# A change to a kernel

A Trainium2 kernel in Tile for eight cores. Each change is traced through the code before it is run; then its result is given, and at the end why.

## The inputs

From the reference program:

~~~python
kernel_name = 'mk_cond_resid_d2_seqx_r4_2562d1'
~~~

The reference program's inputs, by name, type and shape, before any split over the cores:

~~~text
x: bfloat16 [64, 64, 512]
cond_2048: bfloat16 [64, 512]
L0_cond_W_ih: bfloat16 [512, 1536]
L0_cond_W_hh: bfloat16 [512, 1536]
L0_cond_b_ih: bfloat16 [1536]
L0_cond_b_hh: bfloat16 [1536]
L1_cond_ada_w: bfloat16 [512, 3072]
L1_cond_ada_b: bfloat16 [3072]
L1_cond_qkv_w: bfloat16 [512, 6144]
L1_cond_qkv_b: bfloat16 [6144]
L1_cond_out_w: bfloat16 [2048, 512]
L1_cond_out_b: bfloat16 [512]
L1_cond_ffn_w1: bfloat16 [512, 2048]
L1_cond_ffn_b1: bfloat16 [2048]
L1_cond_ffn_w2: bfloat16 [2048, 512]
L1_cond_ffn_b2: bfloat16 [512]
~~~

## The kernel

This version passes the check below.

~~~python
from contextlib import ExitStack
import concourse.bass as bass
import concourse.tile as tile
from concourse import mybir
from concourse.masks import make_identity
F32 = mybir.dt.float32
BF16 = mybir.dt.bfloat16
AF = mybir.ActivationFunctionType
ALU = mybir.AluOpType
AX = mybir.AxisListType
def input_shard_spec():
    ax = ("core_a", "core_b", "hbm")
    return {"x": (ax, None, None), "cond_2048": (ax, None)}
def kernel(tc, ins, outs):
    nc = tc.nc
    P = 128
    x, cond = ins["x"], ins["cond_2048"]
    out = outs[0]
    pe, dve, act, pool_e = nc.tensor, nc.vector, nc.scalar, nc.gpsimd
    with ExitStack() as es:
        es.enter_context(tc.block(schedule_with_timeline_sim=True))
        cp = es.enter_context(tc.sbuf_pool(name="const", bufs=1))
        pf = es.enter_context(tc.psum_pool(name="psf", bufs=2))
        qp = es.enter_context(tc.sbuf_pool(name="qk", bufs=1))
        lnp = es.enter_context(tc.sbuf_pool(name="lnp", bufs=2))
        gru_es = ExitStack()
        gp = gru_es.enter_context(tc.sbuf_pool(name="gru", bufs=1))
        sp = gru_es.enter_context(tc.sbuf_pool(name="st", bufs=2))
        wes = ExitStack()
        wp = wes.enter_context(tc.sbuf_pool(name="qkvw", bufs=1, side="right"))
        pw_es = ExitStack()
        pw = pw_es.enter_context(tc.psum_pool(name="psw", bufs=5))
        warm = cp.tile([P, 4], F32, name="warm")
        pool_e.memset(warm[:, 0:1], 0.0)
        act.activation(warm[:, 1:2], warm[:, 0:1], AF.Sigmoid)
        condt = cp.tile([8, 512], BF16, name="condt")
        braw = cp.tile([24, P], BF16, name="braw")
        braw2 = cp.tile([96, P], BF16, name="braw2")
        xt = [gp.tile([P, 512], BF16, name=f"xt{c}") for c in range(4)]
        def xload(c, eng):
            eng.dma_start(out=xt[c][:], in_=x[:, 16 * c:16 * c + 16, :])
        xload(0, nc.sync)
        for r0, nm in ((0, "L0_cond_b_ih"), (12, "L0_cond_b_hh")):
            nc.scalar.dma_start(out=braw[r0:r0 + 12, :], in_=ins[nm].rearrange("(a p) -> a p", p=P))
        nc.gpsimd.dma_start(out=condt[:], in_=cond[:, :])
        wih = gp.tile([P, 4, 1536], BF16, name="wih")
        whh = gp.tile([P, 4, 1536], BF16, name="whh")
        def wload(dst, name, eng=nc.sync, cols=None):
            v = ins[name].rearrange("(k p) n -> p k n", p=P)
            for k in range(dst.shape[1]):
                eng.dma_start(out=dst[:, k, :], in_=v[:, k, :] if cols is None else v[:, k, cols])
        def gload(dst, name, gates):
            v = ins[name].rearrange("(k p) n -> p k n", p=P)
            for g in gates:
                nc.sync.dma_start(out=dst[:, :, g * 512:g * 512 + 512], in_=v[:, :, g * 512:g * 512 + 512])
        gload(wih, "L0_cond_W_ih", (0, 1, 2))
        gload(whh, "L0_cond_W_hh", (0, 2, 1))
        xload(1, nc.sync)
        adaw = [sp.tile([P, 4, 512], BF16, name="adaw") for _ in range(2)]
        for i in range(2):
            wload(adaw[i], "L1_cond_ada_w", cols=slice(i * 512, (i + 1) * 512))
        r0 = 0
        for nm, n in (("L1_cond_ada_b", 24), ("L1_cond_qkv_b", 48), ("L1_cond_out_b", 4), ("L1_cond_ffn_b1", 16),
                      ("L1_cond_ffn_b2", 4)):
            nc.sync.dma_start(out=braw2[r0:r0 + n, :], in_=ins[nm].rearrange("(a p) -> a p", p=P))
            r0 += n
        qkvw = wp.tile([P, 4, 6144], BF16, name="qkvw")
        qkv_v = ins["L1_cond_qkv_w"].rearrange("(k p) n -> p k n", p=P)
        def qkvload(c0, n):
            for k in range(4):
                nc.sync.dma_start(out=qkvw[:, k, c0:c0 + n], in_=qkv_v[:, k, c0:c0 + n])
        xload(2, nc.sync)
        qkvload(0, 4096)
        xload(3, nc.sync)
        qkvload(4096, 2048)
        ow = cp.tile([P, 16, 512], BF16, name="ow")
        ow_v = ins["L1_cond_out_w"].rearrange("(k p) n -> p k n", p=P)
        for i in range(4):
            nc.sync.dma_start(out=ow[:, 4 * i:4 * i + 4, :], in_=ow_v[:, 4 * i:4 * i + 4, :])
        ident = cp.tile([P, P], BF16, name="ident")
        make_identity(nc, ident[:])
        ones = cp.tile([P, P], BF16, name="ones")
        pool_e.memset(ones[:], 1.0 / 512)
        onef = cp.tile([P, P], BF16, name="onef")
        pool_e.memset(onef[:], 1.0)
        mhalf = cp.tile([P, 2], F32, name="mhalf")
        pool_e.memset(mhalf[:], -0.5)
        def ftile(shape, dt=F32):
            return pf.tile(shape, dt, name="f")
        heat = gp.tile([P, 512], BF16, name="heat")
        dve.memset(heat[:], 0.0)
        for _ in range(2):
            ps = ftile([P, 512])
            for j in range(5):
                pe.matmul(ps[:], lhsT=heat[:, 0:P], rhs=heat[:], start=True, stop=True)
        xT = cp.tile([P, 4, 8, 64], BF16, name="xT")
        def xtrans(c, ftile=ftile):
            pt = ftile([P, 4, 8, 16], BF16)
            for k in range(4):
                pe.transpose(pt[:, k].rearrange("p b t -> p (b t)"), xt[c][:, k * P:(k + 1) * P], ident[:])
            (act.copy if c % 2 else dve.tensor_copy)(xT[:, :, :, 16 * c:16 * c + 16], pt[:])
        xtrans(0)
        bias = cp.tile([P, 24], F32, name="bias")
        pt = ftile([P, 24], BF16)
        pe.transpose(pt[:], braw[:], ident[:24, :24])
        dve.tensor_copy(bias[:], pt[:])
        bsum = cp.tile([P, 12], F32, name="bsum")
        dve.tensor_add(bsum[:, 0:8], bias[:, 0:8], bias[:, 12:20])
        dve.tensor_copy(bsum[:, 8:12], bias[:, 8:12])
        H = [sp.tile([P, 2, 8, 3], BF16, name=f"H{i}", bufs=4) for i in range(2)]
        condT = cp.tile([P, 4, 8], BF16, name="condT")
        pt = ftile([P, 4, 8], BF16)
        for k in range(4):
            pe.transpose(pt[:, k], condt[:, k * P:(k + 1) * P], ident[:8, :8])
        for i in range(2):
            dve.tensor_copy(H[i][:, :, :, 2], pt[:, 2 * i:2 * i + 2])
        dve.tensor_copy(condT[:], pt[:])
        GR = [gp.tile([P, 64, 2, 8], BF16, name=f"GR{i}") for i in range(2)]
        GN = [gp.tile([P, 64, 32], BF16, name=f"GN{i}") for i in range(2)]
        GZ = [gp.tile([P, 64, 2, 8], BF16, name=f"GZ{i}") for i in range(2)]
        for i in range(2):
            for j in range(2):
                pool_e.tensor_copy(GN[i][:, :, 16 * j:16 * j + 16:2],
                                   bias[:, 20 + 2 * i + j:21 + 2 * i + j].unsqueeze(2).to_broadcast([P, 64, 8]))
        def wtile(shape, dt=F32):
            return pw.tile(shape, dt, name="w")
        def gi(t0, nt, ftile=ftile):
            ts = slice(t0, t0 + nt)
            for g2 in range(6):
                ps = ftile([P, 2, 8, nt])
                for j in range(2):
                    g = 2 * g2 + j
                    for k in range(4):
                        pe.matmul(ps[:, j], lhsT=wih[:, k, g * P:(g + 1) * P], rhs=xT[:, k, :, ts],
                                  start=(k == 0), stop=(k == 3))
                i = g2 % 2
                if g2 < 2:
                    d = GR[i][:, ts]
                elif g2 < 4:
                    d = GZ[i][:, ts]
                else:
                    d = GN[i][:, ts, 1:32:2].rearrange("p t (j b) -> p t j b", j=2)
                if i == 0:
                    dve.tensor_add(d.rearrange("p t j b -> p j b t"), ps[:],
                                   bsum[:, 2 * g2:2 * g2 + 2].unsqueeze(2).unsqueeze(3).to_broadcast([P, 2, 8, nt]))
                else:
                    for j in range(2):
                        act.activation(d[:, :, j].rearrange("p t b -> p b t"), ps[:, j], AF.Identity,
                                       bias=bsum[:, 2 * g2 + j:2 * g2 + j + 1])
        D0r = [[gp.tile([P, 16, 2], F32, name=f"D0r{i}{h}") for i in range(2)] for h in range(2)]
        D0z = [[gp.tile([P, 16, 3], F32, name=f"D0z{i}{h}") for i in range(2)] for h in range(2)]
        D1 = [[gp.tile([P, 16, 3], F32, name=f"D1{i}{h}") for i in range(2)] for h in range(2)]
        for h_ in range(2):
            for i in range(2):
                pool_e.memset(D0r[h_][i][:], 0.0)
                pool_e.memset(D0z[h_][i][:], 0.0)
                pool_e.memset(D0z[h_][i][:, :, 1], -1.0)
        def keep(i, t, h):
            pool_e.tensor_copy(D1[i][t % 2][:, :, 0:3:2], h.unsqueeze(3).to_broadcast([P, 2, 8, 2]).rearrange("p k b c -> p (k b) c"))
        for i in range(2):
            keep(i, 0, H[i][:, :, :, 2])
        y = cp.tile([P, 4, 8, 64], BF16, name="y")
        def fl(ap):
            return ap.rearrange("p a b -> p (a b)")
        REP = 4
        acc = {}
        GATES = (("R", 16, 8, GR), ("N", 32, 4, GN), ("Z", 16, 8, GZ))
        def step(t, H):
            hk = [H[k // 2][:, k % 2, :, 2].unsqueeze(1).to_broadcast([P, REP, 8]) for k in range(4)]
            for nm, w, n, src in GATES:
                if t % n == 0:
                    acc[nm] = [pp.tile([P, REP, n, w], F32, name=f"{nm}{i}") for i in range(2)]
                    for i in range(2):
                        pe.matmul(acc[nm][i][:, 0], lhsT=ident[:], rhs=src[i][:, t:t + n], start=True, stop=False,
                                  skip_group_check=True)
            R, N, Z = (acc[nm] for nm in "RNZ")
            tr, tn = t % 8, t % 4
            def mm(i, gate, ks):
                for j in range(2):
                    g = gate * 4 + 2 * i + j
                    if gate == 0:
                        o = R[i][:, :, tr, 8 * j:8 * j + 8]
                    elif gate == 2:
                        o = N[i][:, :, tn, 16 * j:16 * j + 16:2]
                    else:
                        o = Z[i][:, :, tr, 8 * j:8 * j + 8]
                    for k in ks:
                        pe.matmul(o, lhsT=whh[:, k, g * P:(g + 1) * P], rhs=hk[k], start=False, stop=(k == 3),
                                  skip_group_check=True)
            for gate in (0, 2, 1):
                mm(0, gate, (0, 1))
            mm(0, 0, (2, 3))
            mm(0, 2, (2, 3))
            mm(1, 0, (0, 1, 2, 3))
            mm(0, 1, (2, 3))
            mm(1, 2, (0, 1, 2, 3))
            mm(1, 1, (0, 1, 2, 3))
            Hn = []
            for i in range(2):
                dr, dz = D0r[i][t % 2], D0z[i][t % 2]
                S = sp.tile([P, 32], F32, name=f"S{i}")
                d1 = D1[i][t % 2]
                act.activation(dr[:, :, 1], R[i][:, 0, tr], AF.Sigmoid)
                dve.tensor_tensor_scan(S[:], fl(dr[:]), N[i][:, 0, tn], 0.0, ALU.mult, ALU.add)
                act.activation(dz[:, :, 2], Z[i][:, 0, tr], AF.Sigmoid, scale=-1.0)
                act.activation(d1[:, :, 1], S[:, 1:32:2], AF.Tanh)
                h_ = sp.tile([P, 2, 8, 3], BF16, name=f"H{i}", bufs=4)
                dve.tensor_tensor_scan(h_[:].rearrange("p k b c -> p (k b c)"), fl(dz[:]), fl(d1[:]), 0.0, ALU.mult, ALU.add)
                Hn.append(h_)
            for i in range(2):
                keep(i, t + 1, Hn[i][:, :, :, 2])
            for i in range(2):
                pool_e.tensor_add(y[:, 2 * i:2 * i + 2, :, t], xT[:, 2 * i:2 * i + 2, :, t], Hn[i][:, :, :, 2])
            return Hn
        B_ADA, B_QKV, B_OUT, B_F1, B_F2 = 0, 24, 72, 76, 92
        bias2 = cp.tile([P, 96], F32, name="bias2")
        biasb = cp.tile([P, 96], BF16, name="biasb")
        def bias_load():
            pt = ftile([P, 96], BF16)
            pe.transpose(pt[:], braw2[:], ident[:96, :96])
            dve.tensor_copy(bias2[:], pt[:])
            pool_e.tensor_copy(biasb[:], bias2[:])
        ada = cp.tile([P, 24, 8], F32, name="ada")
        class Fill:
            n = 0
            tags = None
        def atile(shape, dt=F32):
            Fill.n += 1
            return qtile(shape, dt) if Fill.tags and Fill.n % 3 else ftile(shape, dt)
        def ada_rows(i0, i1):
            for i in range(i0, i1):
                ps = atile([P, 4, 8])
                for j in range(4):
                    for k in range(4):
                        pe.matmul(ps[:, j], lhsT=adaw[i][:, k, j * P:(j + 1) * P], rhs=condT[:, k],
                                  start=(k == 0), stop=(k == 3))
                dve.scalar_tensor_tensor(
                    ada[:, 4 * i:4 * i + 4, :], ps[:], 1.0 if i in (1, 4) else 0.0,
                    bias2[:, B_ADA + 4 * i:B_ADA + 4 * i + 4].unsqueeze(2).to_broadcast([P, 4, 8]), ALU.add, ALU.add)
        def layernorm(src, dst, i_sh, b0, nb, nt, pool, fast, ftile=ftile):
            n = nb * nt
            kw = max(1, 256 // n)
            ps = ftile([P, nb, nt])
            for k in range(4):
                pe.matmul(ps[:], lhsT=ones[:], rhs=src[:, k], start=(k == 0), stop=(k == 3))
            yc = pool.tile([P, 4, nb, nt], BF16, name="yc")
            sq = pool.tile([P, 4, nb, nt], BF16, name="sq")
            eng = dve if fast else pool_e
            for k in range(0, 4, kw):
                kr = slice(k, k + kw)
                dve.tensor_sub(yc[:, kr], src[:, kr], ps[:].unsqueeze(1).to_broadcast([P, kw, nb, nt]))
                if nt == 64:
                    act.activation(sq[:, kr], yc[:, kr], AF.Square)
                else:
                    eng.tensor_mul(sq[:, kr], yc[:, kr], yc[:, kr])
            yield
            m = (n + P - 1) // P
            p_ = min(n, P)
            ps2 = ftile([p_, m])
            for j in range(m):
                for k in range(4):
                    pe.matmul(ps2[:, j:j + 1], lhsT=sq[:, k].rearrange("p b t -> p (b t)")[:, j * p_:(j + 1) * p_],
                              rhs=ones[:, 0:1], start=(k == 0), stop=(k == 3))
            ve = pool.tile([p_, m], F32, name="ve")
            dve.tensor_scalar(ve[:], ps2[:], 1e-6, None, op0=ALU.add)
            rs = pool.tile([p_, m], F32, name="rs")
            pool_e.tensor_tensor(rs[:], ve[:], mhalf[:p_, 0:m], op=ALU.pow)
            dg = pool.tile([p_, m, p_], BF16, name="dg")
            for j in range(m):
                dve.tensor_scalar(dg[:, j], ident[:p_, :p_], rs[:, j:j + 1], None, op0=ALU.mult)
            yield
            ps3 = ftile([P, nb, nt])
            pf3 = ps3[:].rearrange("p b t -> p (b t)")
            for j in range(m):
                pe.matmul(pf3[:, j * p_:(j + 1) * p_], lhsT=onef[:p_, :], rhs=dg[:, j], start=True, stop=True)
            for k in range(0, 4, kw):
                kr = slice(k, k + kw)
                def mod(i_):
                    return ada[:, 4 * i_ + k:4 * i_ + k + kw, b0:b0 + nb].unsqueeze(3).to_broadcast([P, kw, nb, nt])
                dve.tensor_mul(yc[:, kr], yc[:, kr], ps3[:].unsqueeze(1).to_broadcast([P, kw, nb, nt]))
                e2 = eng if k < 3 else pool_e
                e2.tensor_mul(yc[:, kr], yc[:, kr], mod(i_sh + 1))
                e2.tensor_add(dst[:, kr], yc[:, kr], mod(i_sh))
        x1 = cp.tile([P, 4, 8, 64], BF16, name="x1")
        q = qp.tile([P, 16, 8, 64], BF16, name="q", offset=0)
        kk = qp.tile([P, 16, 8, 64], BF16, name="kk", offset=16384)
        V = [cp.tile([P, 2048], BF16, name=f"V{i}") for i in range(4)]
        def x1ts(t0, nt):
            return x1[:, :, :, t0:t0 + nt]
        def ln1(t0, nt, fast=False):
            return layernorm(y[:, :, :, t0:t0 + nt], x1ts(t0, nt), 0, 0, 8, nt, lnp, fast)
        def qkproj(t0, nt, heads):
            ts = slice(t0, t0 + nt)
            x1v = x1ts(t0, nt)
            hw = 256 // (8 * nt)
            for h0 in heads[::hw]:
                for isk in range(2):
                    ps = atile([P, hw, 8, nt])
                    for j in range(hw):
                        c = (16 * isk + h0 + j) * P
                        for k in range(4):
                            pe.matmul(ps[:, j], lhsT=qkvw[:, k, c:c + P], rhs=x1v[:, k], start=(k == 0), stop=(k == 3))
                    if isk:
                        act.copy(kk[:, h0:h0 + hw, :, ts], ps[:])
                    else:
                        dve.tensor_add(q[:, h0:h0 + hw, :, ts], ps[:],
                                       bias2[:, B_QKV + h0:B_QKV + h0 + hw].unsqueeze(2).unsqueeze(3)
                                       .to_broadcast([P, hw, 8, nt]))
        def vproj(i, n):
            ps = ftile([P, 512])
            for k in range(4):
                pe.matmul(ps[:], lhsT=x1[:, k, 2 * i:2 * i + 2, :].rearrange("p b t -> p (b t)"),
                          rhs=qkvw[:, k, 4096 + n * 512:4096 + (n + 1) * 512], start=(k == 0), stop=(k == 3))
            act.copy(V[i][:, n * 512:(n + 1) * 512], ps[:])
        gi(0, 16, wtile)
        for c in ():
            xtrans(c, wtile)
            gi(16 * c, 16, wtile)
        pw_es.close()
        pp = gru_es.enter_context(tc.psum_pool(name="ps", bufs=1, reuse_waits="tile"))
        for c in range(4):
            for t in range(16 * c, 16 * c + 16):
                H = step(t, H)
            if c < 3:
                xtrans(c + 1)
                gi(16 * c + 16, 16)
        bias_load()
        ada_rows(0, 2)
        for _ in ln1(0, 8):
            pass
        def weave(ln, parts):
            for f in parts:
                next(ln, None)
                f()
            for _ in ln:
                pass
        for i in range(2, 5):
            adaw.append(wih[:, :, (i - 2) * 512:(i - 1) * 512])
        adaw.append(sp.tile([P, 4, 512], BF16, name="adaw")[:])
        for i in range(2, 6):
            wload(adaw[i], "L1_cond_ada_w", cols=slice(i * 512, (i + 1) * 512))
        qkproj(0, 8, range(0, 8))
        weave(ln1(8, 8), [lambda h=h: qkproj(0, 8, range(h, h + 4)) for h in (8, 12)])
        qkproj(8, 8, range(0, 8))
        weave(ln1(16, 16), [lambda h=h: qkproj(8, 8, range(h, h + 4)) for h in (8, 12)])
        qkproj(16, 16, range(0, 10))
        weave(ln1(32, 16), [lambda h=h: qkproj(16, 16, range(h, h + 2)) for h in (10, 12, 14)])
        qkproj(32, 16, range(0, 8))
        ada_rows(2, 6)
        obias = cp.tile([P, 4], F32, name="obias")
        pso = ftile([P, 4])
        for d in range(4):
            for h in range(16):
                pe.matmul(pso[:, d:d + 1], lhsT=ow[:, h, d * P:(d + 1) * P], rhs=biasb[:, B_QKV + 32 + h:B_QKV + 33 + h],
                          start=(h == 0), stop=(h == 15))
        dve.tensor_add(obias[:], pso[:], bias2[:, B_OUT:B_OUT + 4])
        act.activation(warm[:, 2:3], H[1][:, 0, 0:1, 2], AF.Exp)
        gru_es.close()
        tp = es.enter_context(tc.sbuf_pool(name="tail", bufs=1, reuse_waits="tile"))
        every = {(b, 0): qp.tile([64 if b > 3 else P, 8, 512], BF16, name=f"every{b}", offset=8192 * i)
                 for i, b in enumerate((0, 2))}
        for b in (4, 5, 6):
            every[b, 0] = qp.tile([64, 8, 512], BF16, name=f"every{b}", offset=8192 * (b - 2))
        for h in range(2):
            every[7, 256 * h] = qp.tile([64, 8, 256], BF16, name=f"every7{h}", offset=8192 * 5 + 4096 * h)
        t2 = es.enter_context(tc.sbuf_pool(name="tail2", bufs=2, reuse_waits="tile"))
        pq = es.enter_context(tc.psum_pool(name="pst", bufs=1, reuse_waits="tile"))
        def qtile(shape, dt=F32):
            return pq.tile(shape, dt, name="o", bufs=4)
        def ttile(shape, dt=BF16):
            return pq.tile(shape, dt, name="t")
        def ltile(shape, dt=F32):
            return pq.tile(shape, dt, name="l")
        Fill.tags = True
        weave(ln1(48, 8), [lambda h=h: qkproj(32, 16, range(h, h + 2)) for h in (8, 10, 12)])
        weave(ln1(56, 8, True), [lambda: (qkproj(32, 16, range(14, 16)), qkproj(48, 8, range(0, 4))),
                                 lambda: qkproj(48, 8, range(4, 12)), lambda: qkproj(48, 8, range(12, 16))])
        PT = [tp.tile([P, 8, 2, 128], BF16, name=f"PT{g}") for g in range(2)]
        Pns = {}
        def softmax(g, hq):
            S = qtile([P, 2, 4, 64])
            for x2 in range(2):
                for b4 in range(4):
                    for h2 in range(2):
                        h = (hq * 2 + x2) * 2 + h2
                        pe.matmul(S[h2 * 64:(h2 + 1) * 64, x2, b4, :], lhsT=q[:, h, 4 * g + b4, :],
                                  rhs=kk[:, h, 4 * g + b4, :], start=True, stop=True)
            Sv = S[:].rearrange("p x b s -> p (x b) s")
            mx = t2.tile([P, 8], F32, name="mx")
            dve.tensor_reduce(mx[:], Sv, AX.X, ALU.max)
            sx = t2.tile([P, 8, 64], F32, name="sx")
            dve.tensor_sub(sx[:], Sv, mx[:].unsqueeze(2).to_broadcast([P, 8, 64]))
            E = t2.tile([P, 8, 64], BF16, name="E", bufs=3)
            act.activation(E[:], sx[:], AF.Exp, scale=128.0 ** -0.5)
            if (g, hq) == (1, 3):
                act.activation(warm[:, 3:4], E[:, 0, 0:1], AF.Gelu)
            sm = t2.tile([P, 8], F32, name="sm")
            dve.tensor_reduce(sm[:], E[:], AX.X, ALU.add)
            ri = t2.tile([P, 8], F32, name="ri")
            dve.reciprocal(ri[:], sm[:])
            Pn = Pns[g, hq] = t2.tile([P, 8, 64], BF16, name="Pn", bufs=4)
            pool_e.tensor_mul(Pn[:], E[:], ri[:].unsqueeze(2).to_broadcast([P, 8, 64]))
        def probsT(g, hq):
            Pn = Pns.pop((g, hq))
            pt = ttile([P, 2, 2, 128])
            for x2 in range(2):
                for u in range(2):
                    pe.transpose(pt[:, x2, u], Pn[:, 4 * x2 + 2 * u:4 * x2 + 2 * u + 2].rearrange("p b s -> p (b s)"), ident[:])
            act.copy(PT[g][:, 2 * hq:2 * hq + 2], pt[:])
        attnT = [tp.tile([P, 16, 256], BF16, name=f"attnT{g}") for g in range(2)]
        def pv(g, hhs=(0, 1)):
            for hh in hhs:
                O = [qtile([P, 8, 64]) for _ in range(4)]
                for h8 in range(8):
                    h = hh * 8 + h8
                    for b4 in range(4):
                        bs = slice(64 * (b4 % 2), 64 * (b4 % 2) + 64)
                        pe.matmul(O[b4][:, h8, :], lhsT=V[2 * g + b4 // 2][bs, h * P:(h + 1) * P],
                                  rhs=PT[g][bs, h // 2, b4 // 2, (h % 2) * 64:(h % 2) * 64 + 64],
                                  start=True, stop=True, tile_position=(64 * (b4 % 2), 0))
                for b4 in range(4):
                    (act.copy if g or b4 % 2 else dve.tensor_copy)(
                        attnT[g][:, hh * 8:hh * 8 + 8, b4 * 64:(b4 + 1) * 64], O[b4][:])
        seq = [(g, hq) for g in range(2) for hq in range(4)]
        units = [(i, n) for i0 in (0, 2) for n0 in (0, 2) for i in (i0, i0 + 1) for n in (n0, n0 + 1)]
        for i, (g, hq) in enumerate(seq):
            if g == 0:
                qkproj(56, 8, range(4 * hq, 4 * hq + 4))
            softmax(g, hq)
            for u in units[2 * i:2 * i + 2][:1 if i > 5 else 2]:
                vproj(*u)
            if i >= 2:
                probsT(*seq[i - 2])
        pv(0, (0,))
        vproj(*units[13])
        probsT(1, 2)
        pv(0, (1,))
        vproj(*units[15])
        probsT(1, 3)
        wes.close()
        t3 = es.enter_context(tc.sbuf_pool(name="tail3", bufs=1, side="right", reuse_waits="tile"))
        w1 = t3.tile([P, 4, 2048], BF16, name="w1")
        wload(w1, "L1_cond_ffn_w1")
        w2 = t3.tile([P, 16, 512], BF16, name="w2")
        w2_v = ins["L1_cond_ffn_w2"].rearrange("(k p) n -> p k n", p=P)
        for i in range(4):
            nc.sync.dma_start(out=w2[:, 4 * i:4 * i + 4, :], in_=w2_v[:, 4 * i:4 * i + 4, :])
        xm = [tp.tile([P, 4, 4, 64], BF16, name=f"xm{g}") for g in range(2)]
        x2 = [tp.tile([P, 4, 4, 64], BF16, name=f"x2{g}") for g in range(2)]
        def gated(dst, ps, bcol, i_, d, b0, nb):
            dve.scalar_tensor_tensor(dst, ps, bcol, ada[:, 4 * i_ + d, b0:b0 + nb].unsqueeze(2).to_broadcast([P, nb, 64]),
                                     ALU.add, ALU.mult)
        def outproj(g, ds=range(4)):
            for d in ds:
                ps = ftile([P, 4, 64])
                for h in range(16):
                    pe.matmul(ps[:], lhsT=ow[:, h, d * P:(d + 1) * P], rhs=attnT[g][:, h, :], start=(h == 0), stop=(h == 15))
                tmp = t2.tile([P, 4, 64], F32, name="tmp")
                gated(tmp[:], ps[:], obias[:, d:d + 1], 2, d, 4 * g, 4)
                dve.tensor_add(xm[g][:, d], tmp[:], y[:, d, 4 * g:4 * g + 4, :])
        def ln2(g):
            return layernorm(xm[g][:], x2[g][:], 3, 4 * g, 4, 64, tp, True, ltile)
        hTs = {}
        def ffn1(b0, nb, ms=range(16)):
            g, n = b0 // 4, nb * 64
            if b0 not in hTs:
                hTs[b0] = t3.tile([P, 16, n], BF16, name=f"hT{nb}", bufs=2 if nb == 1 else 1)
            hT = hTs[b0]
            mg = 4 if nb == 1 else 1
            xs = x2[g][:, :, b0 % 4:b0 % 4 + nb, :].rearrange("p k b t -> p k (b t)")
            for m0 in ms[::mg]:
                ps = qtile([P, mg, n])
                for j in range(mg):
                    m = m0 + j
                    for k in range(4):
                        pe.matmul(ps[:, j], lhsT=w1[:, k, m * P:(m + 1) * P], rhs=xs[:, k],
                                  start=(k == 0), stop=(k == 3))
                for j in range(mg):
                    m = m0 + j
                    act.activation(hT[:, m, :], ps[:, j], AF.Gelu, bias=bias2[:, B_F1 + m:B_F1 + m + 1])
        def ffn2(bh, b0, nb):
            g, n = b0 // 4, nb * 64
            hT = hTs[bh]
            c0 = (b0 - bh) * 64
            hs = 2 if b0 == 7 else 1
            w = 4 // hs
            r = t2.tile([P, 4, nb, 64], F32, name="r")
            pool_e.tensor_add(r[:], xm[g][:, :, b0 % 4:b0 % 4 + nb], y[:, :, b0:b0 + nb, :])
            fin = t2.tile([P, 4, nb, 64], BF16, name="fin")
            mine = t3.tile([n, 512], BF16, name=f"mine{b0}")
            for d in range(4):
                ps = ftile([P, nb, 64])
                for m in range(16):
                    pe.matmul(ps[:], lhsT=w2[:, m, d * P:(d + 1) * P], rhs=hT[:, m, c0:c0 + n],
                              start=(m == 0), stop=(m == 15))
                tmp = t2.tile([P, nb, 64], F32, name="tmp2")
                gated(tmp[:], ps[:], bias2[:, B_F2 + d:B_F2 + d + 1], 5, d, b0, nb)
                dve.tensor_add(fin[:, d], tmp[:], r[:, d])
                if d % w == 0:
                    pt = (ltile if d else ttile)([n, w, 128], BF16)
                pe.transpose(pt[:, d % w], fin[:, d].rearrange("p b t -> p (b t)"), ident[:])
                if d % w == w - 1:
                    send(b0, n, (d - w + 1) * P, w * P, pt, mine)
        def send(b0, n, c0, w, pt, mine):
            cs = slice(c0, c0 + w)
            ev = every[b0, c0]
            dve.tensor_copy(mine[:, cs], pt[:].rearrange("p d n -> p (d n)"))
            recv = cc.sems[list(every).index((b0, c0))]
            cc.remote_dma_broadcast_einops(ev[:], mine[:, cs], remote_sem=recv, repeat="R p f -> S p R f")
            cc.wait_inc(recv, 16, acquire=[ev[:]])
            ov = out.rearrange("(r b) t d -> r (b t) d", r=8)[:, b0 * 64:b0 * 64 + n, cs]
            nc.sync.dma_start(out=ov.rearrange("r n d -> n r d"), in_=ev[:])
        outproj(0, (0, 1, 2))
        pv(1, (0,))
        outproj(0, (3,))
        pv(1, (1,))
        l0 = ln2(0)
        next(l0)
        outproj(1, (0,))
        next(l0)
        outproj(1, (1,))
        next(l0, None)
        outproj(1, (2, 3))
        l1 = ln2(1)
        with tc.collective(replica_groups=[list(range(8))], shared_outs=[e[:] for e in every.values()], sems=len(every)) as cc:
            ffn1(0, 4, range(0, 4))
            next(l1)
            ffn1(0, 4, range(4, 8))
            next(l1)
            ffn1(0, 4, range(8, 12))
            next(l1, None)
            ffn1(0, 4, range(12, 16))
            ffn2(0, 0, 2)
            ffn1(4, 1)
            ffn2(0, 2, 2)
            for b0 in (4, 5, 6, 7):
                if b0 < 7:
                    ffn1(b0 + 1, 1)
                ffn2(b0, b0, 1)
~~~

## The check

Each version is built for the chip and then run in the instruction-level simulator with its race detector on. The run must end, and the outputs must be finite and agree with the reference within bounds. A version can fail by a data race, a semaphore race, a deadlock, NaN or inf, wrong values, a read of memory that it has not written, or a refusal by the build. The simulator fills memory that was never written with NaN and refuses most reads of bytes that still belong to an earlier tile. Tile gives a tile its slot at its first write; tiles of one tag take their slots in the order in which the code first writes them, while other ready work may be reordered; a deadlock over slots is found when the kernel is built. The race detector takes semaphore waits and drains, with what follows from them, as order. Queue order serves between TensorE's matmuls and transposes, except in the row-tile case below; on another engine it does not order a compute instruction's write after an earlier compute instruction's read, whatever the distance. It also counts as data races, when nothing orders them, two engines on one PSUM bank and 32-partition quadrant, reads included; two matmuls from different row tiles of one tiling mode into one bank and quadrant; and two Pool instructions in which different Q7 cores both read or both write the same 16 partitions, the cores being counted from each operand's start partition. A wait on an engine's compute instruction covers its earlier compute instructions. Most reads of SBUF or PSUM bytes last written under another tensor's name are refused, padding included.

## Change 1, to the kernel above

~~~diff
--- before.py
+++ after.py
@@ -301,7 +301,7 @@
                         for k in range(4):
                             pe.matmul(ps[:, j], lhsT=qkvw[:, k, c:c + P], rhs=x1v[:, k], start=(k == 0), stop=(k == 3))
                     if isk:
-                        act.copy(kk[:, h0:h0 + hw, :, ts], ps[:])
+                        (pool_e.tensor_copy if t0 < 48 and (h0 // hw) % 2 else act.copy)(kk[:, h0:h0 + hw, :, ts], ps[:])
                     else:
                         dve.tensor_add(q[:, h0:h0 + hw, :, ts], ps[:],
                                        bias2[:, B_QKV + h0:B_QKV + h0 + hw].unsqueeze(2).unsqueeze(3)
@@ -372,7 +372,7 @@
         def ltile(shape, dt=F32):
             return pq.tile(shape, dt, name="l")
         Fill.tags = True
-        weave(ln1(48, 8), [lambda h=h: qkproj(32, 16, range(h, h + 2)) for h in (8, 10, 12)])
+        weave(ln1(48, 8, True), [lambda h=h: qkproj(32, 16, range(h, h + 2)) for h in (8, 10, 12)])
         weave(ln1(56, 8, True), [lambda: (qkproj(32, 16, range(14, 16)), qkproj(48, 8, range(0, 4))),
                                  lambda: qkproj(48, 8, range(4, 12)), lambda: qkproj(48, 8, range(12, 16))])
         PT = [tp.tile([P, 8, 2, 128], BF16, name=f"PT{g}") for g in range(2)]
@@ -423,9 +423,10 @@
                         attnT[g][:, hh * 8:hh * 8 + 8, b4 * 64:(b4 + 1) * 64], O[b4][:])
         seq = [(g, hq) for g in range(2) for hq in range(4)]
         units = [(i, n) for i0 in (0, 2) for n0 in (0, 2) for i in (i0, i0 + 1) for n in (n0, n0 + 1)]
+        qkproj(56, 8, range(0, 4))
         for i, (g, hq) in enumerate(seq):
-            if g == 0:
-                qkproj(56, 8, range(4 * hq, 4 * hq + 4))
+            if g == 0 and hq < 3:
+                qkproj(56, 8, range(4 * hq + 4, 4 * hq + 8))
             softmax(g, hq)
             for u in units[2 * i:2 * i + 2][:1 if i > 5 else 2]:
                 vproj(*u)
~~~

### Trace

1. The diff, hunk by hunk.
   - Hunk 1, in `qkproj`: the evacuation of the K projection, `act.copy(kk[...], ps[:])`, becomes `pool_e.tensor_copy` when `t0 < 48 and (h0 // hw) % 2`. Source is `ps` from `atile([P, hw, 8, nt])`, destination the SBUF tile `kk`.
   - Hunk 2: `ln1(48, 8)` gains `fast=True`, so `eng` in `layernorm` is `dve` instead of `pool_e` for `sq`, `yc` and `dst`.
   - Hunk 3: `qkproj(56, 8, range(0, 4))` is hoisted before the loop; in the loop, trips 0 to 2 with `g == 0` project heads 4 to 15, one trip ahead.

2. Hunk 1, the memory of `ps`. `atile` returns `qtile(...)` or `ftile(...)`. `ftile` is `pf.tile(shape, dt, name="f")`, with `pf = es.enter_context(tc.psum_pool(name="psf", bufs=2))`. `qtile` is `pq.tile`, with `pq` a `tc.psum_pool(name="pst", ...)`. Both branches give PSUM. This agrees with the writer: `pe.matmul(ps[:, j], ...)`, and TensorE writes PSUM only.

3. Hunk 1, does the new branch ever run? First call: `qkproj(0, 8, range(0, 8))`, so `nt = 8`, `hw = 256 // 64 = 4`, and `heads[::4]` gives h0 = 0, 4. At h0 = 0, `0 // 4 % 2 = 0`, so `act.copy`. At h0 = 4, `4 // 4 % 2 = 1` and `t0 = 0 < 48`; for `isk = 1` the call is `pool_e.tensor_copy(kk[:, 4:8, :, 0:8], ps[:])`. A middle call: `qkproj(16, 16, range(0, 10))` has `hw = 2`, h0 = 0, 2, 4, 6, 8, with the Pool branch at 2 and 6. Last calls with `t0 = 32`: `range(14, 16)` has h0 = 14, 14 // 2 = 7, odd, so Pool again. For t0 = 48 and 56 the branch is off.

4. Hunk 1, is the operand legal? `pool_e` is `nc.gpsimd`. The Trainium skill's PSUM page states that GpSimd cannot touch PSUM at all, neither read nor write, and that a GpSimd operation with a PSUM operand fails the back end's verifier. The call names the engine explicitly, `pool_e.tensor_copy`, so no engine choice by Tile can route it elsewhere; only `nc.any` operations are routed. Other Pool work in the kernel reads SBUF: `keep` reads `H`, `pool_e.tensor_add(y...)` reads `xT` and `Hn`, `pool_e.tensor_copy(biasb[:], bias2[:])` reads SBUF, and `layernorm`'s Pool products skip `ps` and `ps3`, which `dve` reads. The new copy is the only Pool instruction with a PSUM operand. It is built unconditionally, since all these conditions are Python values fixed at trace time.

5. Hunk 2: does `fast=True` put an illegal operand on DVE, or change values? With n = 64, `kw = max(1, 256 // 64) = 4`, so the loop has one trip, k = 0. `eng.tensor_mul(sq[:, 0:4], yc, yc)` moves to DVE, with two SBUF inputs. `e2 = eng if k < 3 else pool_e` gives DVE for k = 0. Inputs `yc` and `ada` all start at partition 0, one quadrant. The neighbouring call `ln1(56, 8, True)` has the same shapes on the same engine. The arithmetic is the same product and sum, and Tile tracks the new engine's dependencies. Nothing breaks here.

6. Hunk 3: are heads written before `softmax` reads them? `softmax(0, hq)` reads h = 4·hq to 4·hq + 3 for all 64 positions. The hoisted call writes heads 0 to 3 at t 56:64. Trip 0 writes heads 4 to 7 and then reads 0 to 3; trip 1 writes 8 to 11 and reads 4 to 7; trip 2 writes 12 to 15, reads 8 to 11; trip 3 writes none and reads 12 to 15. The set of heads is covered once. The `x1` columns 56:64 come from `ln1(56, 8, True)`, run to its end by `weave` earlier in the code.

7. Hunk 3, slots: `qkproj` takes two tiles for each call from `atile`, at tags "f" and "o", each read by one evacuation and released; moving a call ahead of `softmax`'s `qtile` keeps no tile open across it. Tag order stays the order of first writes, with no cycle visible.

8. Weighing. Steps 5 to 7 leave hunks 2 and 3 sound. Step 4 is certain on every schedule, met when the Pool copy at `t0 = 0`, h0 = 4 is built, ahead of any simulated instruction. The forecast is a refusal by the build for a GpSimd instruction reading PSUM.

Verdict before the run: the build refuses it (chance of passing: 2 in 100).

### Result

The version was refused by the build.

~~~text
ValueError: I-5049 (InstTensorCopy): ins[0], tensor 'f_5032', is in PSUM, which the Pool engine (nc.gpsimd) cannot read or write, and the compiler refuses it. Issue this instruction on nc.vector or nc.scalar, or give it a tensor in SBUF
~~~

## Trying a fix

Step 4 found this: 'f_5032' is a PSUM tile from ftile, and I-5049 (InstTensorCopy) is the K evacuation given to pool_e.tensor_copy. A repair needs an engine that reads PSUM and still takes these copies off ScalarE, which leaves dve.

~~~diff
--- before.py
+++ after.py
@@ -302,5 +302,5 @@
                             pe.matmul(ps[:, j], lhsT=qkvw[:, k, c:c + P], rhs=x1v[:, k], start=(k == 0), stop=(k == 3))
                     if isk:
-                        (pool_e.tensor_copy if t0 < 48 and (h0 // hw) % 2 else act.copy)(kk[:, h0:h0 + hw, :, ts], ps[:])
+                        (dve.tensor_copy if t0 < 48 and (h0 // hw) % 2 else act.copy)(kk[:, h0:h0 + hw, :, ts], ps[:])
                     else:
                         dve.tensor_add(q[:, h0:h0 + hw, :, ts], ps[:],
~~~

VectorE may read fp32 from PSUM and write BF16 to SBUF, as the copies to attnT do, so the refusal should go. The copy has one PSUM input, the same values, and adds no tile or slot. Tile orders the new engine after the matmuls. No other Pool instruction reads PSUM, and steps 5 to 7 hold for the remaining hunks. The remaining risk is a schedule-dependent fault in a long kernel that the refusal hid. Chance of passing: 93 in 100.

The patched version passed the check.

The run confirms that VectorE can take these K copies in the simulator, and that the three hunks pass together; the patched version was not run on a chip. The patch cures the fault for the check and keeps the copies off ScalarE. It gives up the move to Pool: `dve` now makes them beside its additions into `q`. Hunks 2 and 3 passed only in company, so neither is proven alone.

## Why change 1 failed

The rule that decides the case stands both in the message and on the PSUM page of the Trainium skill: Pool can neither read nor write PSUM, and the compiler refuses such an instruction. Naming `pool_e` leaves no engine to choose.

Before the change `act.copy` protected these lines, since ScalarE may read PSUM. VectorE may read it too, so `dve.tensor_copy` removes the cause just as well.

On a chip. The build refuses this version, so no program exists and nothing reaches a chip.

The trace in hindsight. The forecast was right. Step 4 decided it, resting on step 2 for where `ps` lives and step 3 for the branch being taken. In step 7, "`qkproj` takes two tiles for each call from `atile`" is false: it takes two per trip of `for h0 in heads[::hw]`. With `hw = 4`, `qkproj(56, 8, range(0, 4))` has one trip and two tiles, but `qkproj(48, 8, range(4, 12))` has two trips and four. For the moved calls the count of two holds, so the conclusion stands. The pass of the patched version bears out what steps 5 to 7 conclude for the check, with the hunks taken together: `ln1(48, 8, True)` and the earlier `qkproj(56, ...)` calls build and run with values within the bounds.

To carry over. When a change moves an instruction to `nc.gpsimd`, trace each operand, input or output, to the pool that made it: a single operand from a PSUM pool is enough for the build to refuse the kernel.
